# A change to a kernel

A Trainium2 kernel in Tile. Each change is traced through the code before it is run; then its result is given, and at the end why.

## The inputs

From the reference program:

~~~python
kernel_name = 'mk_adj_preln_d2_adj_128_7406d0'
~~~

The reference program's inputs, by name, type and shape:

~~~text
x: float32 [16, 1024, 128]
adj: float32 [16, 1024, 1024]
nodemask: int32 [16, 1024]
L0_gnn_Wq: float32 [128, 128]
L0_gnn_bq: float32 [128]
L0_gnn_Wk: float32 [128, 128]
L0_gnn_bk: float32 [128]
L0_gnn_Wv: float32 [128, 128]
L0_gnn_bv: float32 [128]
L0_gnn_Wo: float32 [128, 128]
L0_gnn_bo: float32 [128]
L1_gnn_Wr1: float32 [128, 128]
L1_gnn_Wx1: float32 [128, 128]
L1_gnn_b1: float32 [128]
L1_gnn_g1: float32 [128]
L1_gnn_be1: float32 [128]
L1_gnn_Wr2: float32 [128, 128]
L1_gnn_Wx2: float32 [128, 128]
L1_gnn_b2: float32 [128]
L1_gnn_g2: float32 [128]
L1_gnn_be2: float32 [128]
L1_gnn_Wr3: float32 [128, 128]
L1_gnn_Wx3: float32 [128, 128]
L1_gnn_b3: float32 [128]
L1_gnn_g3: float32 [128]
L1_gnn_be3: float32 [128]
L1_gnn_Wl: float32 [384, 128]
L1_gnn_bl: float32 [128]
~~~

## The kernel

This version passes the check below. Parts that the changes do not touch are left out, as marked.

~~~python
import math
from contextlib import ExitStack
from functools import partial
import concourse.bass as bass
import concourse.tile as tile
from concourse import mybir
from concourse.masks import make_identity, make_upper_triangular
from concourse._compat import with_exitstack
F32 = mybir.dt.float32
BF = mybir.dt.bfloat16
F32R = mybir.dt.float32r
F16 = mybir.dt.float16
# ... lines 13 to 19 left out
P = 128
# ... lines 21 to 24 left out
ROUNDS = 7
# ... lines 26 to 28 left out
def swept(ctx: ExitStack, tc: tile.TileContext, t: dict, out: bass.AP, flag: bass.AP):
    nc = tc.nc
    x, adj, nodemask = t["x"], t["adj"], t["nodemask"]
    B, N, D = x.shape
# ... lines 33 to 36 left out
    HN = N // 2
    const = ctx.enter_context(tc.tile_pool(name="const", bufs=1))
# ... lines 39 to 64 left out
    def biases():
# ... lines 66 to 74 left out
        for i in range(3):
            nc.vector.tensor_copy(pieces[i], vecs[i % 2])
            if i < 2:
                nc.vector.tensor_tensor(vecs[1 - i], vecs[i], pieces[i], ALU.subtract)
# ... lines 79 to 87 left out
    kill = const.tile([P, B, NB], F32, name="kill")
    mf = const.tile([P, B * NB], F32, name="mf")
    shared = ctx.enter_context(tc.tile_pool(name="shared", bufs=1))
    def edges(L, b, c, queue, where):
# ... lines 92 to 95 left out
        for h in range(2):
            mr = shared.tile([P, HB, HN], BF, name=f"mr_{L}_{b}_{c}_{h}", tag="mr", bufs=4)
            queue.dma_start(mr, mr_d[b][:, h * HB : (h + 1) * HB, c * HN : (c + 1) * HN])
            mrs.append(mr)
        return aT, mrs
    def masks(aT, mrs):
        def piece(h, j):
            part = aT[:, h * HB + j : h * HB + j + 2, :].rearrange("p j n -> p (j n)")
            nc.vector.scalar_tensor_tensor(
                part, mrs[h][:, j : j + 2, :].rearrange("p j n -> p (j n)"), 0.0, part, ALU.is_equal, ALU.mult
            )
        return [partial(piece, h, j) for h in range(2) for j in range(0, HB, 2)]
# ... lines 108 to 117 left out
    def first_part(p1):
        pool = p1.enter_context(tc.tile_pool(name="p1", bufs=2))
        one = p1.enter_context(tc.tile_pool(name="p1one", bufs=1))
        small = p1.enter_context(tc.tile_pool(name="p1small", bufs=4))
# ... lines 122 to 183 left out
        def node_masks():
# ... lines 185 to 190 left out
            nc.vector.tensor_scalar(
                kill.rearrange("p b k -> p (b k)"), mf, 0.0, -1e5, ALU.is_equal, ALU.mult
# ... lines 193 to 218 left out
        def layer_norm_relu(dst, src, name, lo=0, hi=NB):
# ... lines 220 to 229 left out
            nc.vector.tensor_tensor(apart, st[:, n, 1], st[:, n, 4], ALU.subtract)
# ... lines 231 to 244 left out
        def prepare(b):
            yield False
            xt = xts.pop(b)
# ... lines 248 to 256 left out
            def query_halves(c, g, ps):
                if g == 0:
                    qs.append(pool.tile([P, 2, 2, HN], F32R, name=f"q_{b}_{c}", tag="qM"))
                high, low = (qs[c][:, g, i, :] for i in range(2))
                bias = bqk[:, 1 + g, 0:1]
                nc.scalar.activation(high, ps, AF.Identity, bias=bias)
                yield
                nc.vector.scalar_tensor_tensor(low, ps, bias, high.bitcast(F32), ALU.add, ALU.subtract)
            def key_halves(c, g, ps):
                if g == 0:
                    ks.append(pool.tile([P, 2, HN], F32R, name=f"k_{b}_{c}", tag="kA", bufs=3))
                half = ks[c][:, g, :]
                nc.scalar.activation(half, ps, AF.Identity, bias=bqk[:, 3, g : g + 1], scale=low_rows)
                yield
                nc.vector.scalar_tensor_tensor(
                    half, ps, bqk[:, 1 + g, 1:2], half.bitcast(F32), ALU.add, ALU.subtract
                )
            def both_groups(name, halves, c, banks):
                for g, (at, then) in enumerate((("high", "low"), ("next step", None))):
# ... lines 276 to 333 left out
            else:
# ... lines 335 to 342 left out
                yield "half 1"
# ... lines 344 to 350 left out
            yield "half 0"
            yield True
            yield from query(1)
        def conclude(b, c, acc, xt):
# ... lines 355 to 357 left out
            for g in range(2):
                oT = small.tile([P, HN], F32, name=f"oT_{b}_{c}_{g}", tag="oT", bufs=2)
                nc.scalar.copy(oT, acc[g])
                oTs.append(oT)
            for g in range(2):
                yield True
                on = ps_m.tile([P, HB, 4, 32], F32, name=f"on_{b}_{c}_{g}", tag="m")
                for i in range(HB):
                    nc.tensor.transpose(
                        on[:, i, :, :].rearrange("p h d -> p (h d)"), oTs[g][:, i * P : (i + 1) * P], ident
                    )
                yield "evict by VectorE"
                rd = small.tile([P, HB, 4], F32, name=f"rd_{b}_{c}_{g}", tag="rd", bufs=2)
                nc.vector.reciprocal(rd.unsqueeze(3), on[:, :, :, HD : HD + 1])
                nc.vector.tensor_tensor(
                    cx[:, :, g::2, :], on[:, :, :, :HD], rd.unsqueeze(3).to_broadcast([P, HB, 4, HD]), ALU.mult
                )
                nc.gpsimd.tensor_copy(rden[:, 2 * b + c, :, 4 * g : 4 * g + 4], rd)
            yield True
            pc = ps_m.tile([P, 512], F32, name=f"pc_{b}_{c}", tag="m")
            for i in range(HB):
                nc.tensor.transpose(
                    pc[:, i * P : (i + 1) * P], cx[:, i, :, :].rearrange("p h d -> p (h d)"), ident
                )
            yield "evict"
            cxT = small.tile([P, HN], F32, name=f"cxT_{b}_{c}", tag="oT", bufs=2)
            nc.scalar.copy(cxT, pc)
            yield True
            pr = ps_m.tile([P, HB, D], F32, name=f"pr_{b}_{c}", tag="m")
            start_with(pr, 1)
            for i in range(HB):
                nc.tensor.matmul(
                    pr[:, i, :], cxT[:, i * P : (i + 1) * P], wts["Wo"], start=False, stop=(i == HB - 1)
                )
            yield "evict by VectorE"
            part = xt[:, c * HB : (c + 1) * HB, :]
            nc.vector.tensor_tensor(part, part, pr, ALU.add)
            if c == 1:
                yield False
                nc.sync.dma_start(x1_d[b], xt)
                yield from layer_norm_relu(xt, xt, f"b{b}")
                nc.sync.dma_start(h0_d[b], xt)
        def begin_sage():
            yield False
            load_weights(0)
            load_weights(1)
            yield False
            fetch_h0(0)
            fetch_h0(1)
            for i in range(2):
                ys.append(shared.tile([P, NB, D + 1], F32, name=f"y_{i}", tag="xin", bufs=3))
                nc.gpsimd.memset(ys[i][:, :, D:], 1.0)
            hT = shared.tile([P, N], F32, name="h_0_0", tag="ad", bufs=2)
            ready["sage"] = hT
            for what in (incoming_first, given):
                for c in range(2):
                    yield True
                    yield from what(0, 0, c, hT, "y")
        ready = {}
        made = {}
        first_rows = {}
        def fetch_first(b, queue):
# ... lines 420 to 425 stand in the diff
        def go_on_with(*kinds):
            for steps in beside[::-1] if kinds == ("first",) else beside:
                if steps[1] in kinds:
                    steps[1] = next(steps[0], None)
                    if steps[1] is None:
                        beside.remove(steps)
                    return True
        def attention():
            late = None
            def values(acc, v1, m, g, es, ws):
                for j in range(4):
                    nc.tensor.matmul(
                        acc[g][32 * j : 32 * j + 32, :], v1[:, m, (2 * j + g) * HW : (2 * j + g) * HW + 32],
                        ws[j // 2][:, j % 2, :], start=(m == 0), stop=False,
                    )
                for j in range(4):
                    nc.tensor.matmul(
                        acc[g][32 * j : 32 * j + 32, :], eps8,
                        es[j // 2][:, j % 2, :], start=False, stop=(m == NB - 1),
                    )
            def turn_over(i):
                if i >= len(turns):
                    return
                b, c, m = turns[i]
                a = tiles.pop(i)
                pa = ps_m.tile([P, 512], F32, name=f"pa_{b}_{c}_{m}", tag="m")
                for k in range(HB):
                    nc.tensor.transpose(pa[:, k * P : (k + 1) * P], a[:, k, :], ident)
                yield
                aT = pool.tile([P, 1, HN], F32, name=f"aT_{b}_{c}_{m}", tag="aT", bufs=3)
                nc.scalar.copy(aT[:, 0, :], pa)
                nc.sync.dma_start(aT_d[b][c][:, m, :], aT[:, 0, :])
                nomask = pool.tile([P, 4, HN], BF, name=f"nomask_{b}_{c}_{m}", tag="nomask", bufs=3)
                nc.scalar.activation(
                    nomask[:, 0, :], aT[:, 0, :], AF.Relu, bias=1.0, scale=-1e38, accum_out=zeros[:, i : i + 1]
                )
                for r in range(1, 4):
                    nc.sync.dma_start(nomask[: P - 32 * r, r, :], nomask[32 * r :, 0, :])
                    nc.sync.dma_start(nomask[P - 32 * r :, r, :], nomask[: 32 * r, 0, :])
                tiles[i] = (aT, nomask)
            first_turns = [turn_over(i) for i in range(2)]
            weights = turn_weights()
            next(first_turns[0])
            next(first_turns[0], None)
            rest = prepare(0)
            for step in rest:
                if step == "weights":
                    next(weights)
                elif step == "turn 1":
                    for _ in first_turns[1]:
                        pass
                elif step == "biases":
                    next(bias_pieces)
                elif 0 in ready:
                    beside.append([rest, step])
                    break
            load_x(1)
            load_x(2)
            def scores(i, g):
                if made.get("of") == (i, g):
# ... lines 486 to 492 left out
                    for q in range(2)
                ]
                for j in range(4):
                    for r in range(4):
                        rows, to = slice(32 * r, 32 * r + 32), 32 * ((r + j) % 4)
                        nc.tensor.matmul(
                            scs[j // 2][to : to + 32, j % 2, :], never[rows, rows], nomask[rows, j, :],
                            start=True, stop=False, tile_position=(32 * r, to),
                        )
                go_on_with("behind")
                for half in range(2):
                    for j in range(4):
                        rows = slice(32 * j, 32 * j + 32)
                        nc.tensor.matmul(
                            scs[j // 2][:, j % 2, :], ks[m // HB][rows, g, mm], qs[c][rows, g, half, :],
                            start=False, stop=(half == 1), tile_position=(32 * j, 0),
                        )
                made["of"], made["scores"] = (i, g), scs
                return scs
            for i, (b, c, m) in enumerate(turns):
                if m == 0:
                    if c == 0:
                        xt, _, _, v1 = ready[b]
                    acc = [ps_o.tile([P, HN], F32, name=f"acc_{b}_{c}_{g}", tag=f"acc{g}") for g in range(2)]
                    if c == 0 and b + 1 < B:
                        take_on(prepare(b + 1), len(beside))
                    if c == 1 and b + 1 == B:
                        take_on(begin_sage(), len(beside))
                if c == 1 and m == HB + 1:
                    load_x(b + 2)
                load(i + 3)
                aT = tiles[i][0]
                for g in range(2):
                    scs = scores(i, g)
                    go_on_with(f"half {c}")
                    held = go_on_with("next step") and taken["m"]
                    if g == 0:
                        go_on_with("first")
                        turning = turn_over(i + 2)
                        if not held:
                            next(turning, None)
                    else:
                        go_on_with(True)
                    es, ws = [], []
                    for q in range(2):
                        e = pool.tile([P, 2, HN], F32, name=f"e_{b}_{c}_{m}_{g}_{q}", tag="e", bufs=4)
                        nc.scalar.activation(e, scs[q], AF.Exp, scale=1.0 / math.sqrt(HD))
                        es.append(e)
                        if q == 0:
                            go_on_with("high")
                    if late:
                        values(*late)
                    elif g == 0:
                        go_on_with(True)
                    if g == 0 and held:
                        next(turning, None)
                    if (i, g) == (2, 0):
                        node_masks()
                    go_on_with("evict by VectorE")
                    for q in range(2):
# ... lines 553 to 558 stand in the diff
                    if m == 0 and g == 0 and i > 0:
                        take_on(conclude(*done), 1 if c == 0 else 0)
                        go_on_with(False)
                    go_on_with("evict")
                    if g == 0:
                        next(turning, None)
                    go_on_with(False)
                    if i + g + 1 < len(turns):
                        made["next"] = partial(scores, i + g, 1 - g)
                    yield
                tiles.pop(i)
                done = (b, c, acc, xt)
            values(*late)
            assert not beside
            ready["last"] = conclude(*done)
        upto = one.tile([P, P], BF, name="upto")
        make_upper_triangular(nc, upto, 1.0, diag=True)
        beyond = one.tile([P, P], BF, name="beyond")
        make_upper_triangular(nc, beyond, 1.0, diag=False)
        one_bf = one.tile([P, 1], BF, name="one_bf")
        nc.vector.memset(one_bf, 1.0)
        changed = one.tile([P, NB * B], F32, name="changed")
        MAGIC = 1.5 * 2.0**23
        def each(ap):
            return ap.unsqueeze(1).to_broadcast([P, B, P])
        def each_half(ap):
            return ap.unsqueeze(1).to_broadcast([P, B // 2, P])
        def twice(ap):
            return ap.unsqueeze(2).to_broadcast([P, B, 2])
        def over_rows(pairs):
            return pairs.unsqueeze(2).to_broadcast([P, B, P // 2, 2])
        def in_pairs(tile_):
            return tile_.rearrange("p b (i t) -> p b i t", t=2)
        def dilation():
            rks = [shared.tile([P, B // 2, N + 2], BF, name=f"rk{i}", tag=f"aT{i}") for i in range(2)]
            for rk in rks:
                nc.gpsimd.memset(rk[:, :, 0:2], 0)
            def rk(b, lo, hi):
                return rks[b // (B // 2)][:, b % (B // 2), lo:hi]
            blocks = {}
            def open_block(k):
                left = small.tile([P, B], F32, name=f"left_{k}", tag="left", bufs=2)
                right = signs[:, k, 1, :]
                if k == 0:
                    nc.vector.memset(left, 0.0)
                if k == NB - 1:
                    nc.vector.memset(right, 0.0)
                blocks[k] = (left, right, {}, {})
            def fetch(k, b):
                if k == 0:
                    if b not in first_rows:
                        fetch_first(b, nc.gpsimd)
                    blocks[0][2][b] = first_rows.pop(b)
                    return
                ad = shared.tile([P, N], F32, name=f"ad_{k}_{b}", tag="ad", bufs=2)
                nc.sync.dma_start(ad, adj[b, k * P : (k + 1) * P, :])
                blocks[k][2][b] = ad
            def read(k, b):
                ad = blocks[k][2].pop(b)
                n1 = (k + 1) * P
                if k == 0 and b % 2:
# ... lines 620 to 622 left out
                    ):
                        nc.vector.scalar_tensor_tensor(
                            part, of, 0.0, nothing.to_broadcast([P, of.shape[-1]]), ALU.add, ALU.not_equal,
# ... lines 626 to 633 left out
                        rk(b, 2 + n1, N + 2), ad[:, n1:], AF.Sign, accum_out=blocks[k][1][:, b : b + 1]
                    )
            def fetch_removed(k, b):
                if k > 0:
                    gl = shared.tile([P, N], BF, name=f"gl_{k}_{b}", tag="gl", bufs=2)
                    nc.sync.dma_start(gl[:, : k * P], mr_d[b][:, k, : k * P])
                    blocks[k][3][b] = gl
            def survive(k, b):
                if k > 0:
                    part = rk(b, 2, 2 + k * P)
                    nc.vector.scalar_tensor_tensor(
                        part, part, 0.0, blocks[k][3].pop(b)[:, : k * P], ALU.add, ALU.is_gt,
                        accum_out=blocks[k][0][:, b : b + 1],
                    )
            def last_two(k):
                for b in (B - 2, B - 1):
                    survive(k, b)
                    yield
            open_block(0)
            for b in range(4):
                fetch(0, b)
            for b in range(B):
                read(0, b)
                if b + 4 < B:
                    fetch(0, b + 4)
                yield 0.3, b % 2
            late = iter(())
            for k in range(NB):
                n0 = k * P
                n1 = n0 + P
                left, right = blocks[k][:2]
                dgs = [rks[i][:, :, 2 + n0 : 2 + n1] for i in range(2)]
                halves = [slice(0, B // 2), slice(B // 2, B)]
                up = shared.tile([P, B, P], F16, name=f"up_{k}", tag="mr", bufs=4)
                go_on = shared.tile([P, B, P], BF, name=f"go_on_{k}", tag="mr", bufs=4)
                nc.gpsimd.memset(go_on, 1.0)
                nc.gpsimd.memset(go_on[:, :, 0:1], 0.0)
                for dg, hb in zip(dgs, halves):
                    nc.vector.tensor_tensor(up[:, hb, :], dg, each_half(upto), ALU.mult)
                nc.vector.tensor_scalar(up[:, :, 0:1], up[:, :, 0:1], 1024.0, None, ALU.add)
                next(late, None)
                yield 1.3, 1
                w = shared.tile([P, B, P], F16, name=f"w_{k}", tag="mr", bufs=4)
                pd = None
                for hb in halves:
                    nc.vector.tensor_tensor_scan(
                        w[:, hb, :].rearrange("p b i -> p (b i)"),
                        go_on[:, hb, :].rearrange("p b i -> p (b i)"),
                        up[:, hb, :].rearrange("p b i -> p (b i)"),
                        0.0, ALU.mult, ALU.add,
                    )
                    next(late, None)
                    yield 2.3, 1
                for _ in late:
                    pass
                valid = shared.tile([P, B, P], BF, name=f"valid_{k}", tag="mr", bufs=4)
                cs = small.tile([P, 6, B], F32, name=f"cs_{k}", tag="cs", bufs=2)
                total, most, half, onw, last1, prev = (cs[:, i, :] for i in range(6))
                for c, hb in enumerate(halves):
                    pd = ps_d.tile([P, B // 2, P], BF, name=f"pd_{k}_{c}", tag="d")
# ... lines 694 to 711 stand in the diff
                    taken["d"] = False
                    yield 0.7, 1 - c
                nc.vector.tensor_tensor(valid, valid, each(beyond), ALU.mult)
                yield 1.2, 1
                nc.vector.tensor_tensor(w, w, valid, ALU.mult)
                yield 1.3, 1
                final = shared.tile([P, B, P], BF, name=f"final_{k}", tag="mr", bufs=4)
                nc.vector.tensor_tensor(in_pairs(final), in_pairs(w), over_rows(end16), ALU.is_equal)
                yield 1.3, 1
                hit = shared.tile([P, B, P], BF, name=f"hit_{k}", tag="mr", bufs=4)
# ... lines 722 to 736 stand in the diff
                            nc.vector.tensor_tensor(mosts, most, rest, ALU.subtract)
                            nc.vector.scalar_tensor_tensor(mids, rest, 0.5, half, ALU.mult, ALU.add)
                        nc.vector.tensor_tensor(num, mosts, gone[:, :B], ALU.subtract)
# ... lines 740 to 761 stand in the diff
                    if r in full:
                        for b in range(B):
                            g = gone[:, B + b : B + b + 1]
                            nc.tensor.matmul(g, valid[:, b, :], vb[:, 0, b, 0:1], start=True, stop=False)
                            nc.tensor.matmul(g, final[:, b, :], vb[:, 1, b, 0:1], start=False, stop=True)
                th = small.tile([P, 5, B], F32, name=f"th_{k}", tag="th", bufs=2)
                num, at_odd, off, allof, at_even = (th[:, i, :] for i in range(5))
                high = v[:, 3, :]
# ... lines 770 to 784 stand in the diff
                nc.vector.tensor_tensor(in_pairs(final), in_pairs(final), over_rows(vb[:, 1]), ALU.mult)
                yield 1.3, 1
                nc.vector.tensor_tensor(valid, valid, final, ALU.add)
                nc.vector.tensor_tensor(hit, hit, valid, ALU.add)
                yield 2.5, 1
                for c, hb in enumerate(halves):
                    pd = ps_d.tile([P, B // 2, P], BF, name=f"pr_{k}_{c}", tag="d")
                    for b in range(B // 2):
                        nc.tensor.transpose(pd[:, b, :], hit[:, c * B // 2 + b, :], ident_bf)
                    taken["d"] = True
                    yield 0.0, 1
                    nc.vector.tensor_tensor(dgs[c], dgs[c], pd, ALU.subtract)
                    taken["d"] = False
                    yield 0.7, (1 if c == 0 else "A")
                more = k + 1 < NB
                if more:
                    open_block(k + 1)
                wrs, gms, ers, ets, pairs = {}, {}, {}, {}, {}
                def known(b):
                    if k > 0 and b < B:
                        gms[b] = shared.tile([P, N], BF, name=f"gm_{k}_{b}", tag="gm", bufs=2)
                        nc.sync.dma_start(gms[b][:, :n0], mr_d[b][:, k, :n0])
                known(0)
                for i in range(B + 2):
                    b = i
                    if b < B:
                        row = rk(b, 0, N + 2)
                        nc.vector.tensor_tensor_scan(
                            pair_sums[b % 2], row[:, 0::2], row[:, 1::2], 0.0, ALU.add, ALU.add
                        )
                    b = i - 2
                    if 0 <= b:
                        pe = ps_d.tile([P, NB, P], BF, name=f"pe_{k}_{b}", tag="d")
                        for j in range(NB):
                            nc.tensor.transpose(pe[:, j, :], ers[b][:, j * P : (j + 1) * P], ident_bf)
                        ets[b] = pool.tile([P, NB, P], BF, name=f"et_{k}_{b}", tag="et", bufs=2)
                        nc.scalar.copy(ets[b], pe)
                    yield (1.3 if i < B else 0.0), "B"
                    b = i
                    if b < B:
                        pairs[b] = shared.tile([P, 2, N], BF, name=f"pair_{k}_{b}", tag="mr", bufs=4)
                        wrs[b] = pairs[b][:, 0, :].bitcast(F16)
                        for t, at in enumerate((at_even, at_odd)):
                            nc.scalar.activation(
                                wrs[b][:, t::2], pair_sums[b % 2][:, t : t + HN], AF.Abs,
                                bias=at[:, b : b + 1], scale=2.0,
                            )
                    b = i - 1
                    if 0 <= b < B:
                        er = ers[b] = pairs.pop(b)[:, 1, :]
                        nc.vector.tensor_scalar(
                            er, wrs.pop(b), off[:, b : b + 1], allof[:, b : b + 1], ALU.is_equal, ALU.max
                        )
                        nc.vector.tensor_tensor(er, er, rk(b, 2, N + 2), ALU.mult)
                        if k > 0:
                            nc.vector.tensor_tensor(er[:, :n0], er[:, :n0], gms.pop(b)[:, :n0], ALU.max)
                    known(i + 1)
                    b = i - 2
                    if 0 <= b:
                        if more:
                            read(k + 1, b)
                        er, et = ers.pop(b), ets.pop(b)
                        nc.vector.tensor_tensor(er[:, n0:n1], er[:, n0:n1], et[:, k, :], ALU.max)
                        nc.sync.dma_start(mr_d[b][:, k, :n1], er[:, :n1])
                        if k > 0:
                            nc.sync.dma_start(mr_d[b][:, :k, n0:n1], et[:, :k, :])
                        if more:
                            nc.sync.dma_start(mr_d[b][:, k + 1 :, n0:n1], et[:, k + 1 :, :])
                            if b >= 2:
                                survive(k + 1, b - 2)
                            fetch_removed(k + 1, b)
                    if more and i < B:
                        fetch(k + 1, i)
# ... lines 858 to 864 stand in the diff
            spent, when, ended, counting = 0.0, 0, n_att, []
            for i, _ in enumerate(attention()):
                if when == 1 or when == "AB"[i % 2]:
                    when = 0
                while when == 0 and spent < total * (i + 16) / n_att:
                    if counting:
                        made["next"]()
                    cost, when, *counting = next(todo, (total, 0))
                    spent += cost
                    if cost == total:
                        ended = i
                if i == ended + 2:
                    for c in range(2):
                        ahead[c] = edges(0, 0, c, nc.gpsimd, shared)
                if i + 2 >= n_att:
                    pieces = masks(*ahead[0])
                    for piece in pieces[:2] if i + 2 == n_att else pieces[2:]:
                        piece()
            for _ in todo:
                pass
            return ready["sage"], ready["last"]
        def judge(sample):
            still = small.tile([P, 3], F32, name="still", bufs=1)
            nc.vector.tensor_reduce(still[:, 0:1], changed, AX.X, ALU.add)
            rd = rden.rearrange("p a i h -> p (a i h)")
            fits = pool.tile([P, B * NB * H], F32, name="fits", tag="kA", bufs=3)
            nc.vector.tensor_scalar(fits, rd, 1e25, None, ALU.is_le)
            nc.vector.scalar_tensor_tensor(
                fits, rd, 1e-30, fits, ALU.is_ge, ALU.mult, accum_out=still[:, 1:2]
            )
            nc.vector.tensor_scalar(still[:, 1:2], still[:, 1:2], -1.0, float(B * NB * H), ALU.mult, ALU.add)
            nc.vector.tensor_tensor(still[:, 0:1], still[:, 0:1], still[:, 1:2], ALU.add)
            nc.vector.tensor_reduce(still[:, 1:2], signs, AX.XYZ, ALU.add)
            nc.vector.tensor_reduce(still[:, 2:3], zeros, AX.X, ALU.add)
            nc.vector.tensor_tensor(still[:, 1:2], still[:, 1:2], still[:, 2:3], ALU.add)
            nc.vector.tensor_scalar(still[:, 1:2], still[:, 1:2], -float(B * NB * N), None, ALU.add)
            rounded = small.tile([P, 2, D], F32R, name="rounded", tag="oT", bufs=2)
            nc.scalar.copy(rounded[:, 0], sample)
            nc.vector.tensor_copy(rounded[:, 1], sample)
            words = rounded.bitcast(F32)
            nc.vector.scalar_tensor_tensor(
                words[:, 0], words[:, 0], 0.0, words[:, 1], ALU.add, ALU.not_equal, accum_out=still[:, 2:3]
            )
            nc.vector.tensor_tensor(still[:, 0:1], still[:, 0:1], still[:, 2:3], ALU.add)
            pf = ps_m.tile([P, 512], F32, name="pf", tag="m")
            nc.tensor.matmul(pf[:, :2], ones, still[:, 0:2], start=True, stop=True)
            bad = small.tile([1, 2], F32, name="bad", bufs=1)
            nc.vector.tensor_scalar(bad, pf[:1, :2], 0.0, None, ALU.not_equal)
            nc.vector.tensor_tensor(flag, bad[:, 0:1], bad[:, 1:2], ALU.max)
        return beside_attention, judge
    banks = {"n": (ps_d, "d"), "o": (ps_o, "acc0"), "t": (ps_o, "acc1"), "y": (ps_m, "m")}
    def bank(name, tag):
        if tag == "g":
            return ps_s.tile([P, 2, 512], F32, name=name, tag="sc")[:, 0, :]
        where, tag = banks[tag]
        return where.tile([P, 512], F32, name=name, tag=tag)
    places = [("Wr1", "Wx1", "Wr2", "Wx2"), ("Wr3", "Wx3", "Wl0", "Wl1"), ("Wl2", "bl")]
    wts = {}
    def load_weights(i):
        w4 = shared.tile([P, 4, D], F32, name=f"weights_{i}", tag="gl" if i < 2 else "gm", bufs=2)
# ... lines 925 to 934 left out
    def sums_so_far(L, b):
        prev = shared.tile([P, NB, D], F32, name=f"acc_{L}_{b}", tag="s", bufs=2)
        nc.gpsimd.dma_start(prev, x1_d[b] if L == 0 else acc_d[0][b])
        return prev
    def add_bias(b, prev):
# ... lines 940 to 946 left out
        nc.vector.tensor_tensor(prev, prev, tb, ALU.add)
        yield
    def output_part(L, b, c, hT, prev, tag):
        py = bank(f"py_{L}_{b}_{c}", tag).rearrange("p (k d) -> p k d", d=D)
# ... lines 951 to 955 left out
        for i in range(HB):
            k = k0 + i
            nc.vector.scalar_tensor_tensor(
                prev[:, k, :], py[:, i, :], mf2[:, b * NB + k : b * NB + k + 1], prev[:, k, :],
                ALU.mult, ALU.add,
            )
        if c == 1:
            nc.gpsimd.dma_start(acc_d[L][b], prev)
# ... lines 964 to 1063 left out
    def move_in():
        late["pool"] = ctx.enter_context(tc.tile_pool(name="p2", bufs=2))
        fetch(3)
        for b in range(B):
            hTs.append(late["pool"].tile([P, N], F32, name=f"hT{b}", bufs=1))
        late["small"] = ctx.enter_context(tc.tile_pool(name="p2small", bufs=3))
# ... lines 1070 to 1081 left out
    ):
# ... lines 1083 to 1086 left out
        for L in range(3):
# ... lines 1088 to 1096 left out
            for b in range(B):
# ... lines 1098 to 1100 left out
                prev = sums_so_far(L - 1, b) if L > 0 else None
                for c in range(2):
# ... lines 1103 to 1106 left out
                    if c == 0 and more:
                        beside[0] = partial(incoming, L, b + 1, 0, hTn, affine)
                        beside[1] = partial(incoming, L, b + 1, 1, hTn, affine)
# ... lines 1110 to 1113 left out
                    if c == 1 and L > 0:
                        at_end = b + 2 >= B
                        parts = [output_part(L - 1, b, h, hT, prev, held.pop(0) if at_end else "y") for h in range(2)]
                        if at_end:
                            last_parts += parts
                        else:
                            beside[1] = partial(whole, parts[0])
                            beside[2] = partial(whole, parts[1])
                    biased = add_bias(b, prev) if c == 0 and L == 1 else None
# ... lines 1123 to 1125 left out
                    this = nodes(L, b, c, hT, ahead.pop(i)[0])
# ... lines 1127 to 1202 left out
        for i in range(B // 4):
# ... lines 1204 to 1206 left out
            outs.append(tile_)
# ... lines 1208 to 1213 left out
        def products(b):
# ... lines 1215 to 1219 left out
            hT = hs.pop(b)
# ... lines 1221 to 1244 left out
        before = None
# ... lines 1246 to 1262 left out
def walked(ctx: ExitStack, tc: tile.TileContext, t: dict, out: bass.AP):
    nc = tc.nc
    x, adj, nodemask = t["x"], t["adj"], t["nodemask"]
    B, N, D = x.shape
# ... lines 1267 to 1270 left out
    HN = N // 2
    NTRI = tri(NB)
    const = ctx.enter_context(tc.tile_pool(name="g_const", bufs=1))
# ... lines 1274 to 1297 left out
    kill = const.tile([B, N], BF, name="kill")
    mf = const.tile([P, B * NB], F32, name="mf")
    with ExitStack() as p1:
        pool = p1.enter_context(tc.tile_pool(name="g_p1", bufs=2))
        one = p1.enter_context(tc.tile_pool(name="g_p1one", bufs=1))
        small = p1.enter_context(tc.tile_pool(name="g_p1small", bufs=4))
# ... lines 1304 to 1309 left out
        nc.vector.tensor_scalar(kill, nm_i, 0.0, -1e5, ALU.is_equal, ALU.mult)
# ... lines 1311 to 1336 left out
        def layer_norm_relu(dst, src, name):
# ... lines 1338 to 1340 left out
            nc.vector.tensor_tensor(dst, src, last(st[:, 0, :], D), ALU.subtract)
# ... lines 1342 to 1349 left out
        def attention():
            for b in range(B):
# ... lines 1352 to 1390 left out
                for k in range(NB):
# ... lines 1392 to 1394 left out
                    nc.vector.tensor_scalar(nomask, at, 0.0, -BIG, ALU.is_equal, ALU.mult)
# ... lines 1396 to 1459 left out
        def dilation():
            dg = one.tile([B, P, P + 2], U8, name="dg")
            nc.vector.memset(dg, 0)
            for k in range(NB):
# ... lines 1464 to 1470 left out
                for b in range(B):
                    ad = pool.tile([P, N], F32, name=f"ad_{k}_{b}", tag="rows", bufs=3)
                    nc.sync.dma_start(ad, adj[b, n0:n1, :])
                    if k > 0:
                        nc.vector.scalar_tensor_tensor(
                            rk[:, b, 1 : 1 + n0], ad[:, :n0], 0.0, mtri[b][:, low],
                            ALU.is_gt, ALU.is_gt, accum_out=cnt[:, 0, b : b + 1],
                        )
                    nc.vector.tensor_scalar(
                        rk[:, b, 1 + n0 : 1 + n1], ad[:, n0:n1], 0.0, None, ALU.is_gt
                    )
                    if n1 < N:
                        nc.vector.tensor_scalar(
                            rk[:, b, 1 + n1 :], ad[:, n1:], 0.0, None, ALU.is_gt, ALU.add,
# ... lines 1485 to 1491 left out
                left = small.tile([B, P], F32, name=f"left_{k}", tag="left", bufs=2)
                nc.vector.tensor_scalar(left, pc[:B, :P], 2.0, 1.0, ALU.mult, ALU.add)
                right = small.tile([B, P], F32, name=f"right_{k}", tag="right", bufs=2)
                nc.vector.scalar_tensor_tensor(
                    right, pc[:B, P : 2 * P], -6.25, kill[:, n0:n1], ALU.add, ALU.add
                )
                th = small.tile([B, 3, P], F32, name=f"th_{k}", tag="th", bufs=2)
                for n in range(P):
                    w = small.tile([B, P + 1], F32, name=f"w_{k}_{n}", tag="w", bufs=2)
                    nc.vector.tensor_tensor_scan(
                        w, dg[:, n, 0 : P + 1], dg[:, n, 1 : P + 2], left[:, n : n + 1], ALU.add, ALU.add
                    )
                    z = small.tile([B, 1], F32, name=f"z_{k}_{n}", tag="z")
                    nc.vector.tensor_scalar(
                        z, w[:, P : P + 1], 0.5, right[:, n : n + 1], ALU.mult, ALU.add
                    )
                    y = small.tile([B, 1], F32, name=f"y_{k}_{n}", tag="y")
                    nc.vector.tensor_scalar(
                        y, z, float(2**24 + 6), float(2**24), ALU.add, ALU.subtract
                    )
                    t1, t2, ta = (th[:, i, n : n + 1] for i in range(3))
                    nc.vector.scalar_tensor_tensor(t1, z, 4.75, y, ALU.is_gt, ALU.mult)
                    nc.vector.tensor_scalar(t2, y, 2.0, None, ALU.mult)
                    nc.vector.scalar_tensor_tensor(ta, z, 0.05, z, ALU.mult, ALU.mult)
                    if n + 1 < P:
                        col = dg[:, n + 1 :, n + 1]
                        wn = w[:, n + 1 : P]
                        nc.vector.scalar_tensor_tensor(col, wn, t1, col, ALU.not_equal, ALU.mult)
                        nc.vector.scalar_tensor_tensor(col, wn, t2, col, ALU.not_equal, ALU.mult)
# ... lines 1521 to 1531 left out
                for b in range(B):
# ... lines 1533 to 1537 left out
                    if k > 0:
                        m = mtri[b][:, low]
                        nc.vector.scalar_tensor_tensor(m, rk[:, b, 1 : 1 + n0], ta, m, ALU.is_ge, ALU.max)
                        nc.vector.scalar_tensor_tensor(m, wr[:, :n0], t1, m, ALU.is_equal, ALU.max)
                        nc.vector.scalar_tensor_tensor(m, wr[:, :n0], t2, m, ALU.is_equal, ALU.max)
# ... lines 1543 to 1545 left out
                    nc.vector.scalar_tensor_tensor(eh, wr[:, n0:], t1, eh, ALU.is_equal, ALU.max)
                    nc.vector.scalar_tensor_tensor(eh, wr[:, n0:], t2, eh, ALU.is_equal, ALU.max)
# ... lines 1548 to 1559 left out
        for i, _ in enumerate(attention()):
            while done * n_att < (i + 1) * n_dil:
# ... lines 1562 to 1565 left out
    const = ctx.enter_context(tc.tile_pool(name="g_const2", bufs=1))
# ... lines 1567 to 1582 left out
    small = ctx.enter_context(tc.tile_pool(name="g_p2small", bufs=3))
    ps = ctx.enter_context(tc.tile_pool(name="g_p2ps", bufs=1, space=PSUM))
    hs = [None] * B
    def dilated(b, c):
        aT = pool.tile([P, NB, HN], F32, name=f"aT0_{b}_{c}", tag="aT", bufs=3)
        for i in range(c * HB, (c + 1) * HB):
# ... lines 1589 to 1592 left out
            if i + 1 < NB:
# ... lines 1594 to 1598 left out
                nc.vector.scalar_tensor_tensor(
                    ad[:, n1:], pm[:, i + 1 :, :].rearrange("p j n -> p (j n)"), 0.0, ad[:, n1:],
                    ALU.is_equal, ALU.mult, accum_out=deg[:, at, 1:2],
                )
            nc.vector.scalar_tensor_tensor(
                ad[:, :n1], mtri[b][:, tri(i) * P : tri(i + 1) * P], 0.0, ad[:, :n1],
                ALU.is_equal, ALU.mult, accum_out=deg[:, at, 0:1],
# ... lines 1606 to 1621 left out
    def output_part(L, b, hT):
        prev = pool.tile([P, NB, D], F32, name=f"acc_{L}_{b}", tag="acc")
        nc.sync.dma_start(prev, x1_d[b] if L == 0 else acc_d[L - 1][b])
        cols = slice(b * NB, (b + 1) * NB)
        if L == 0:
            tb = pool.tile([P, NB, D], F32, name=f"tb_{b}", tag="h0in")
            nc.gpsimd.tensor_tensor(tb, mid(bl_bc, NB), last(mf[:, cols], D), ALU.mult)
            nc.gpsimd.tensor_tensor(prev, prev, tb, ALU.add)
        for c in range(2):
# ... lines 1631 to 1637 left out
            part = prev[:, c * HB : (c + 1) * HB, :]
            nc.gpsimd.tensor_tensor(part, part, yt, ALU.add)
        if L == 2:
            nc.sync.dma_start(out[b].rearrange("(k p) d -> p k d", p=P), prev)
        else:
            nc.sync.dma_start(acc_d[L][b], prev)
# ... lines 1644 to 1650 left out
    for L in range(3):
        wr, wx, bias = wts[f"Wr{L + 1}"], wts[f"Wx{L + 1}"], vec[f"b{L + 1}"]
        psum_m = ps.tile([P, HB * D], F32, name=f"psum_m{L}", tag="stat")
        for b in range(B):
# ... lines 1655 to 1665 left out
            else:
                aTs = []
                for c in range(2):
                    aT = pool.tile([P, NB, HN], F32, name=f"aT_{L}_{b}_{c}", tag="aT", bufs=3)
                    nc.sync.dma_start(aT, adjT_d[b][c])
                    aTs.append(aT)
# ... lines 1672 to 1719 left out
        for b in range(B):
            nc.vector.tensor_tensor(hs[b], hs[b], mid(mean, NB), ALU.subtract)
# ... lines 1722 to 1765 left out
~~~

## The check

Each version is built for the chip and then run in the instruction-level simulator with its race detector on. The run must end, and the outputs must be finite and agree with the reference within bounds. A version can fail by a data race, a semaphore race, a deadlock, NaN or inf, wrong values, a read of memory that it has not written, or a refusal by the build. The simulator fills memory that was never written with NaN and refuses most reads of bytes that still belong to an earlier tile. Tile gives a tile its slot at its first write; tiles of one tag take their slots in the order in which the code first writes them, while other ready work may be reordered; a deadlock over slots is found when the kernel is built. The race detector takes semaphore waits and drains, with what follows from them, as order. Queue order serves between TensorE's matmuls and transposes, except in the row-tile case below; on another engine it does not order a compute instruction's write after an earlier compute instruction's read, whatever the distance. It also counts as data races, when nothing orders them, two engines on one PSUM bank and 32-partition quadrant, reads included; two matmuls from different row tiles of one tiling mode into one bank and quadrant; and two Pool instructions in which different Q7 cores both read or both write the same 16 partitions, the cores being counted from each operand's start partition. A wait on an engine's compute instruction covers its earlier compute instructions. Most reads of SBUF or PSUM bytes last written under another tensor's name are refused, padding included.

## Change 1, to the kernel above

~~~diff
--- before.py
+++ after.py
@@ -420,6 +420,7 @@
             first_rows[b] = shared.tile([P, N], F32, name=f"ad_0_{b}", tag="mr", bufs=4)
             queue.dma_start(first_rows[b], adj[b, :P, :])
         beside = []
+        amid = []
         taken = {"d": False, "m": False}
         def take_on(steps, at):
             beside.insert(at, [steps, next(steps)])
@@ -553,6 +554,8 @@
                         w = pool.tile([P, 2, HN], F32, name=f"w_{b}_{c}_{m}_{g}_{q}", tag="w", bufs=4)
                         nc.vector.tensor_tensor(w, es[q], aT.to_broadcast([P, 2, HN]), ALU.mult)
                         ws.append(w)
+                        while q == 0 and amid:
+                            amid.pop()()
                         if q == 0:
                             go_on_with("low")
                     late = (acc, v1, m, g, es, ws)
@@ -694,18 +697,18 @@
                     for b in range(B // 2):
                         nc.tensor.transpose(pd[:, b, :], dgs[c][:, b, :], ident_bf)
                     if c == 0:
-                        nc.vector.tensor_scalar(onw, w[:, :, P - 1], 1024.0, None, ALU.subtract)
+                        nc.gpsimd.tensor_scalar(onw, w[:, :, P - 1], 1024.0, None, ALU.subtract)
                         for dg, of in zip(dgs, halves):
                             nc.vector.tensor_reduce(last1[:, of], dg, AX.X, ALU.add)
                     else:
-                        nc.vector.tensor_tensor(total, left, right, ALU.add)
-                        nc.vector.tensor_tensor(total, total, last1, ALU.add)
-                        nc.vector.tensor_tensor(most, total, kill[:, :, k], ALU.add)
-                        nc.vector.tensor_tensor(onw, onw, right, ALU.add)
-                        nc.vector.scalar_tensor_tensor(half, total, -0.5, onw, ALU.mult, ALU.add)
-                        nc.vector.tensor_scalar(half, half, 0.25, None, ALU.add)
+                        nc.gpsimd.tensor_tensor(total, left, right, ALU.add)
+                        nc.gpsimd.tensor_tensor(total, total, last1, ALU.add)
+                        nc.gpsimd.tensor_tensor(most, total, kill[:, :, k], ALU.add)
+                        nc.gpsimd.tensor_tensor(onw, onw, right, ALU.add)
+                        nc.gpsimd.scalar_tensor_tensor(half, total, -0.5, onw, ALU.mult, ALU.add)
+                        nc.gpsimd.tensor_scalar(half, half, 0.25, None, ALU.add)
                         end16 = small.tile([P, B, 2], F16, name=f"end16_{k}", tag="at16", bufs=2)
-                        nc.vector.tensor_scalar(end16, twice(onw), 1024.0, None, ALU.add)
+                        nc.gpsimd.tensor_scalar(end16, twice(onw), 1024.0, None, ALU.add)
                     taken["d"] = True
                     yield (2.5 if c == 0 else 1.4), 1
                     nc.vector.tensor_tensor(valid[:, hb, :], pd, up[:, hb, :], ALU.mult)
@@ -722,15 +725,15 @@
                 gone = vb = None
                 parts = small.tile([P, 2, B], F32, name=f"parts_{k}", tag="parts", bufs=2)
                 mosts, mids = parts[:, 0, :], parts[:, 1, :]
-                nc.vector.tensor_copy(mosts, most)
-                nc.vector.tensor_copy(mids, half)
+                nc.gpsimd.tensor_copy(mosts, most)
+                nc.gpsimd.tensor_copy(mids, half)
                 full = {2, ROUNDS - 1} if k < 5 else {0, 2, 4, ROUNDS - 1} if k == 5 else set(range(ROUNDS))
                 for r in range(ROUNDS):
                     v = small.tile([P, 5, B], F32, name=f"v_{k}_{r}", tag="v", bufs=2)
                     num, y, c, high, lost = (v[:, i, :] for i in range(5))
                     if gone is None:
-                        nc.vector.tensor_copy(num, most)
-                        nc.vector.tensor_copy(y, half)
+                        nc.gpsimd.tensor_copy(num, most)
+                        nc.gpsimd.tensor_copy(y, half)
                     else:
                         if r - 1 in full:
                             rest = gone[:, B : 2 * B]
@@ -740,22 +743,25 @@
                         nc.vector.scalar_tensor_tensor(y, gone[:, :B], 0.5, mids, ALU.mult, ALU.add)
                     taken["d"] = False
                     if r == ROUNDS - 1:
-                        nc.vector.tensor_copy(prev, num)
-                    nc.vector.tensor_scalar(c, y, MAGIC, MAGIC - 5120.0, ALU.add, ALU.subtract)
-                    nc.vector.tensor_scalar(high, num, 10.5, None, ALU.is_gt)
+                        nc.gpsimd.tensor_copy(prev, num)
+                    nc.gpsimd.tensor_scalar(c, y, MAGIC, MAGIC - 5120.0, ALU.add, ALU.subtract)
+                    nc.gpsimd.tensor_scalar(high, num, 10.5, None, ALU.is_gt)
                     at16 = small.tile([P, B, 2], F16, name=f"at16_{k}_{r}", tag="at16", bufs=2)
-                    nc.vector.scalar_tensor_tensor(at16, twice(high), -4096.0, twice(c), ALU.mult, ALU.add)
+                    nc.gpsimd.scalar_tensor_tensor(at16, twice(high), -4096.0, twice(c), ALU.mult, ALU.add)
                     if r in full:
                         vb = small.tile([P, 2, B, 2], BF, name=f"vb_{k}_{r}", tag="vb", bufs=2)
-                        nc.vector.scalar_tensor_tensor(
+                        nc.gpsimd.scalar_tensor_tensor(
                             vb[:, 0], twice(num), 1.5, twice(high), ALU.is_gt, ALU.subtract
                         )
-                        nc.vector.scalar_tensor_tensor(c, y, 5120.0, c, ALU.add, ALU.is_gt)
-                        nc.vector.tensor_tensor(vb[:, 1], twice(c), twice(high), ALU.mult)
-                    yield (1.6 if r in full else 1.0), (1 if r in (1, 3) else 0)
-                    nc.vector.tensor_tensor(in_pairs(hit), in_pairs(w), over_rows(at16), ALU.is_equal)
+                        nc.gpsimd.scalar_tensor_tensor(c, y, 5120.0, c, ALU.add, ALU.is_gt)
+                        nc.gpsimd.tensor_tensor(vb[:, 1], twice(c), twice(high), ALU.mult)
+                    amid.append(
+                        partial(nc.vector.tensor_tensor, in_pairs(hit), in_pairs(w), over_rows(at16), ALU.is_equal)
+                    )
                     taken["d"] = True
-                    yield 1.3, 1, "counts"
+                    yield (2.0 if r in full else 1.7), 1, "counts"
+                    while amid:
+                        amid.pop()()
                     gone = ps_d.tile([P, 512], F32, name=f"gone_{k}_{r}", tag="d")
                     for b in range(B):
                         nc.tensor.matmul(gone[:, b : b + 1], hit[:, b, :], one_bf, start=True, stop=True)
@@ -770,15 +776,15 @@
                 nc.vector.tensor_tensor(mosts, most, gone[:, B : 2 * B], ALU.subtract)
                 nc.vector.tensor_tensor(num, mosts, gone[:, :B], ALU.subtract)
                 taken["d"] = False
-                nc.vector.tensor_tensor(changed[:, k * B : (k + 1) * B], num, prev, ALU.not_equal)
-                nc.vector.tensor_scalar(high, num, 10.5, None, ALU.is_gt)
-                nc.vector.scalar_tensor_tensor(allof, num, 1.5, high, ALU.is_gt, ALU.subtract)
-                nc.vector.tensor_scalar(num, num, 0.5, 0.25, ALU.mult, ALU.add)
-                nc.vector.tensor_scalar(num, num, MAGIC, MAGIC, ALU.add, ALU.subtract)
-                nc.vector.tensor_scalar(at_odd, num, -3.0, None, ALU.mult)
-                nc.vector.tensor_scalar(at_even, num, -3.0, 2.0, ALU.mult, ALU.add)
-                nc.vector.scalar_tensor_tensor(off, num, 1.0, high, ALU.add, ALU.mult)
-                nc.vector.tensor_scalar(off, off, -1.0, None, ALU.add)
+                nc.gpsimd.tensor_tensor(changed[:, k * B : (k + 1) * B], num, prev, ALU.not_equal)
+                nc.gpsimd.tensor_scalar(high, num, 10.5, None, ALU.is_gt)
+                nc.gpsimd.scalar_tensor_tensor(allof, num, 1.5, high, ALU.is_gt, ALU.subtract)
+                nc.gpsimd.tensor_scalar(num, num, 0.5, 0.25, ALU.mult, ALU.add)
+                nc.gpsimd.tensor_scalar(num, num, MAGIC, MAGIC, ALU.add, ALU.subtract)
+                nc.gpsimd.tensor_scalar(at_odd, num, -3.0, None, ALU.mult)
+                nc.gpsimd.tensor_scalar(at_even, num, -3.0, 2.0, ALU.mult, ALU.add)
+                nc.gpsimd.scalar_tensor_tensor(off, num, 1.0, high, ALU.add, ALU.mult)
+                nc.gpsimd.tensor_scalar(off, off, -1.0, None, ALU.add)
                 yield 2.0, 1
                 nc.vector.tensor_tensor(in_pairs(valid), in_pairs(valid), over_rows(vb[:, 0]), ALU.mult)
                 yield 1.3, 1
@@ -858,7 +864,7 @@
                     yield (2.9 if i < B else 1.2), ("A" if i < B + 1 else 1)
                 late = last_two(k + 1) if more else iter(())
         def beside_attention():
-            block = 1.3 + 4.6 + 3.9 + 1.4 + 1.2 + 2.6 + ROUNDS * 2.5 + 2.0 + 5.1 + 1.4 + B * 4.2 + 2.4
+            block = 1.3 + 4.6 + 3.9 + 1.4 + 1.2 + 2.6 + ROUNDS * 1.9 + 2.0 + 5.1 + 1.4 + B * 4.2 + 2.4
             total = B * 0.3 + NB * block
             n_att = 2 * B * 2 * NB
             todo = dilation()
~~~

### Trace

1. The diff, hunk by hunk.
 - Hunk 1 adds the Python list `amid`.
 - Hunk 2 makes `attention` run the entries of `amid` after the first `w` multiply (q == 0) of each step.
 - Hunk 3 moves the block sums (`onw`, `total`, `most`, `half`, `end16`) to GpSimd. The tiles are `cs` and the tag `at16`.
 - Hunk 4 moves the first copies into `mosts`, `mids`, `num` and `y`.
 - Hunk 5 moves `prev`, `c`, `high`, `at16` and `vb`. It also defers the `hit` comparison (tag `mr`) into `amid` and merges two yields into one.
 - Hunk 6 moves the final thresholds (`changed`, `th`, `high`).
 - Hunk 7 changes the per-round cost in `block` from 2.5 to 1.9.

2. Does any moved instruction touch PSUM? The Trainium skill's PSUM page states that GpSimd can neither read nor write it. Around the moved instructions the dilation's PSUM tiles are `pd` and `gone`.
 - The reads of `gone` are `mosts = most - rest`, `mids` from `rest`, `num = mosts - gone[:, :B]`, `y` from `gone[:, :B]`, and after the loop the two subtractions before `taken["d"] = False`. Each of these stays `nc.vector`. The multiply and the subtraction that read `pd` stay there too.
 - Moved operands come from `cs`, `parts`, `v`, `th`, `vb`, `at16`, `changed` and `kill`, whose pools are `small`, `one` and `const`, and from `left` (`small`), `right` (`signs`) and `w` (`shared`).
 - The allocation of `signs` is left out. `nc.vector.memset(right, 0.0)` and the accumulator outputs into it do not settle its memory, but its lifetime across all NB blocks and its read in `judge` fit a constant SBUF tile. No moved operand is shown to be in PSUM.

3. Are the operand forms usable on GpSimd? All moved operands have P partitions starting at 0, with free-axis slices or zero-step broadcasts such as `twice(high)`, and dtypes F32, F16 or BF. No moved instruction has an accumulator output, and none works across partitions. The GPSIMD page of the Trainium skill describes ordinary elementwise work in which core k serves partitions 16k to 16k+15. It does not list `scalar_tensor_tensor` separately, so the support of that form remains an open risk; nothing printed contradicts it.

4. Do consecutive Pool instructions race? An example is the chain `total = left + right`, `total += last1`, `most = total + kill`. Every operand starts at partition 0, so each 16-partition group is read and written by the same core in each instruction, and the chain's own reads after writes run through one tile, for which the framework makes the waits. Reads after writes across Pool and VectorE run through tiles, for which the framework makes the waits. `last1` is written by VectorE in the c == 0 trip and read by Pool in the c == 1 trip, in that program order. `onw` and `last1` share the `cs` tile but occupy different bytes. The later `w = w * valid` on VectorE overwrites bytes that Pool read for `onw`; that is a tracked write after read on one tile, and the cross-engine wait comes with it.

5. Can the deferred `hit` run late or with the wrong operands? `partial(nc.vector.tensor_tensor, in_pairs(hit), in_pairs(w), over_rows(at16), ...)` evaluates its arguments when it is made, so later rebinding of `at16` cannot alter it, and `w` is the dilation's own tile.
 - Round 0: `at16_k_0` is written on Pool, the partial is appended, and the yield gives (cost, 1, "counts"). The driver leaves its `while` because `when` is 1. The next attention step writes its `w` for q == 0 and pops `amid`, which emits `hit`. The driver then calls `made["next"]()` and resumes. The second `while amid` finds nothing, and the matmuls read `hit`.
 - Round 3 behaves the same.
 - Round 6: after resumption the `gone` matmuls and, since `ROUNDS - 1` is in `full`, the `vb` matmuls follow. Should no attention step have popped the entry, the generator's own loop pops it before the matmuls. `hit` is always written before it is read in that round.

6. Does deferral disturb the slots of tag `mr`, bufs=4? In a block the first writes come in the order `up`/`go_on`, `w`, `valid`, `final`, `hit`. `go_on` is last read by the scans and `up` by the `valid` multiply. That leaves `w`, `valid`, `final` and `hit` as four live tiles. The printed attention code writes no other `mr` tile between `final` and the popped `hit`; the pair tiles come after the block's subtraction of `hit`. The `edges` tiles are fetched only after `ended`. The four slots suffice.

7. Does tag `at16`, bufs=2, cycle on itself? The sequence is `end16`, `at16_k_0`, `at16_k_1`. `end16` is last read when `final` is made, before round 0. `at16_k_1` takes that slot. `at16_k_2` takes the slot of round 0, whose deferred `hit` was emitted before round 1 began. For `v`, the round r buffer replaces that of r-2, and each `vb` replaces the one two before it; their readers are all earlier in the code. No wait points forward.

8. Can PE, VectorE and Pool wait in a ring? `hit` waits for Pool's `at16`, Pool's `at16` waits for VectorE's `num` and `y`, and those wait for the previous `gone`, which waits for the previous `hit`. Every edge points to an earlier instruction. Scores issued between `hit` and the `gone` matmuls use other PSUM tiles.

9. Does merging the yields starve other work? Now `taken["d"]` goes False and back to True without a yield, so at each round's yield it is True. Who tests it stands in left-out lines of `both_groups` and `prepare`. There are seven such steps per block, and it is False at the yields right after each write of `valid`, around `final` and after the thresholds, so work that avoids the bank has other times. The rounds formerly took nine steps with `when` equal to 1 (seven plus r = 1 and 3) and now take seven. The dilation is therefore not pushed later.

10. Is the cost sum consistent? For k < 5 the rounds cost 2·2.0 + 5·1.7 = 12.5 against 7·1.9 = 13.3; with all seven rounds full they cost 14.0. The yields pace issue. A pacing error alone cannot drop instructions.

11. Are values preserved? The operations and constants are unchanged, with the same output dtypes. `MAGIC` is added and subtracted in F32 in the same order. `prev` copies `num` in the last round before the final comparison, as before. `changed` is written for each block before `judge` reduces it.

12. Weighing: no certain fault was found. The riskiest new access is the deferred `hit` before the `gone` matmuls, closed by `while amid: amid.pop()()` ahead of them. What remains is whether the builder takes the three-operand form on GpSimd, and bank choices in unseen lines. The forecast is that the version passes, with a build refusal as the leading alternative.

Verdict before the run: it passes the check (chance of passing: 72 in 100).

### Result

The version was refused by the build.

~~~text
ValueError: I-1305: Engine Pool is invalid for TensorScalarPtr instruction. Must be DVE. A scalar_tensor_tensor runs only on the Vector engine (DVE), and the compiler refuses the program. Use nc.vector.scalar_tensor_tensor
  line 1751, in adj_attention_then_dilated_sage: swept(tc, t, out, flag)
  line 1090, in swept: hT, last_rows = attend()
  line 878, in beside_attention: cost, when, *counting = next(todo, (total, 0))
  line 708, in dilation: nc.gpsimd.scalar_tensor_tensor(half, total, -0.5, onw, ALU.mult, ALU.add)
~~~

## Trying a fix

The message says that `scalar_tensor_tensor` becomes a TensorScalarPtr instruction, which must be on DVE; engine Pool is invalid. Its last frame is the `half` line of the block sums. Change 1 moved that line from `nc.vector` to `nc.gpsimd`, and it is the first call of that form that the dilation reaches: the Pool calls before it are `tensor_scalar` on `onw` and `tensor_tensor` on `total`, `most` and `onw`, and the message names none of them. Step 3 left the support of the form open and did not settle it. The change moved the same form in five more places: `at16`, `vb[:, 0]`, the second `c`, `allof` and `off`. This repair issues these six on VectorE; the other moved instructions and the deferred `hit` can stay. Splitting each into two Pool instructions would need scratch tiles and could alter the instruction sequence for no need.

~~~diff
--- before.py
+++ after.py
@@ -706,5 +706,5 @@
                         nc.gpsimd.tensor_tensor(most, total, kill[:, :, k], ALU.add)
                         nc.gpsimd.tensor_tensor(onw, onw, right, ALU.add)
-                        nc.gpsimd.scalar_tensor_tensor(half, total, -0.5, onw, ALU.mult, ALU.add)
+                        nc.vector.scalar_tensor_tensor(half, total, -0.5, onw, ALU.mult, ALU.add)
                         nc.gpsimd.tensor_scalar(half, half, 0.25, None, ALU.add)
                         end16 = small.tile([P, B, 2], F16, name=f"end16_{k}", tag="at16", bufs=2)
@@ -748,11 +748,11 @@
                     nc.gpsimd.tensor_scalar(high, num, 10.5, None, ALU.is_gt)
                     at16 = small.tile([P, B, 2], F16, name=f"at16_{k}_{r}", tag="at16", bufs=2)
-                    nc.gpsimd.scalar_tensor_tensor(at16, twice(high), -4096.0, twice(c), ALU.mult, ALU.add)
+                    nc.vector.scalar_tensor_tensor(at16, twice(high), -4096.0, twice(c), ALU.mult, ALU.add)
                     if r in full:
                         vb = small.tile([P, 2, B, 2], BF, name=f"vb_{k}_{r}", tag="vb", bufs=2)
-                        nc.gpsimd.scalar_tensor_tensor(
+                        nc.vector.scalar_tensor_tensor(
                             vb[:, 0], twice(num), 1.5, twice(high), ALU.is_gt, ALU.subtract
                         )
-                        nc.gpsimd.scalar_tensor_tensor(c, y, 5120.0, c, ALU.add, ALU.is_gt)
+                        nc.vector.scalar_tensor_tensor(c, y, 5120.0, c, ALU.add, ALU.is_gt)
                         nc.gpsimd.tensor_tensor(vb[:, 1], twice(c), twice(high), ALU.mult)
                     amid.append(
@@ -779,10 +779,10 @@
                 nc.gpsimd.tensor_tensor(changed[:, k * B : (k + 1) * B], num, prev, ALU.not_equal)
                 nc.gpsimd.tensor_scalar(high, num, 10.5, None, ALU.is_gt)
-                nc.gpsimd.scalar_tensor_tensor(allof, num, 1.5, high, ALU.is_gt, ALU.subtract)
+                nc.vector.scalar_tensor_tensor(allof, num, 1.5, high, ALU.is_gt, ALU.subtract)
                 nc.gpsimd.tensor_scalar(num, num, 0.5, 0.25, ALU.mult, ALU.add)
                 nc.gpsimd.tensor_scalar(num, num, MAGIC, MAGIC, ALU.add, ALU.subtract)
                 nc.gpsimd.tensor_scalar(at_odd, num, -3.0, None, ALU.mult)
                 nc.gpsimd.tensor_scalar(at_even, num, -3.0, 2.0, ALU.mult, ALU.add)
-                nc.gpsimd.scalar_tensor_tensor(off, num, 1.0, high, ALU.add, ALU.mult)
+                nc.vector.scalar_tensor_tensor(off, num, 1.0, high, ALU.add, ALU.mult)
                 nc.gpsimd.tensor_scalar(off, off, -1.0, None, ALU.add)
                 yield 2.0, 1
~~~

All six `scalar_tensor_tensor` calls that the change moved are back on VectorE, so no printed call of that form remains on Pool. No tile, slot or constant changes. The new Pool-to-VectorE crossings, such as `c` to `at16` and `off` back to Pool, run through tracked tiles and point to earlier instructions. The first refusal may hide another, over a comparison on Pool, or a fault of the merged yields in left-out lines. A pass is still the likelier result. Chance of passing: 73 in 100.

The patched version was refused by the build.

~~~text
AssertionError: tensor_tensor on nc.gpsimd: not_equal with in0 dt.float32, in1 dt.float32 and out dt.float32 has no Pool-engine datapath: with a floating-point out the Pool engine runs only pow, or add, subtract and mult on floating-point inputs (neuron-cc: NCC_IBIR766 "the Pool engine only supports pow/add/subtract/mult for float TensorTensor", or NCC_IXCG966 / NCC_IXCG083 when in0 is a 32- or 64-bit integer); use nc.vector.tensor_tensor
  line 1751, in adj_attention_then_dilated_sage: swept(tc, t, out, flag)
  line 1090, in swept: hT, last_rows = attend()
  line 878, in beside_attention: cost, when, *counting = next(todo, (total, 0))
  line 779, in dilation: nc.gpsimd.tensor_tensor(changed[:, k * B : (k + 1) * B], num, prev, ALU.not_equal)
~~~

### A second try, on top of the first

The first fault is gone, and one that it hid now shows: the build passed the block sums and all rounds of the first block and stopped in the final thresholds. The message names the `tensor_tensor` that writes `changed` from `num` and `prev` with `ALU.not_equal`. Both inputs and the output are float32, and for a floating-point output the Pool engine has only pow, add, subtract and mult. Change 1 moved that comparison from `nc.vector`. The other `tensor_tensor` calls moved to Pool are the additions into `total`, `most` and `onw` and the multiply into `vb[:, 1]`, all allowed by the message. The moved `is_gt` on `high` is a `tensor_scalar`, and the same form was accepted in the rounds. A repair has to issue only the `changed` comparison on VectorE; the first patch stays.

~~~diff
--- before.py
+++ after.py
@@ -777,5 +777,5 @@
                 nc.vector.tensor_tensor(num, mosts, gone[:, :B], ALU.subtract)
                 taken["d"] = False
-                nc.gpsimd.tensor_tensor(changed[:, k * B : (k + 1) * B], num, prev, ALU.not_equal)
+                nc.vector.tensor_tensor(changed[:, k * B : (k + 1) * B], num, prev, ALU.not_equal)
                 nc.gpsimd.tensor_scalar(high, num, 10.5, None, ALU.is_gt)
                 nc.vector.scalar_tensor_tensor(allof, num, 1.5, high, ALU.is_gt, ALU.subtract)
~~~

The comparison is back on the engine that the message asks for, and no other moved `tensor_tensor` uses a comparison. It reads `prev` from Pool and `num` before Pool halves it in place; both orders are tracked on tiles, the second as a write after a read. The remaining threshold lines on Pool are `tensor_scalar` forms close to those already accepted. What could still fail is unseen so far: the simulator run, with races, and the bank choices of left-out lines under the merged yields. Chance of passing: 77 in 100.

The patched version passed the check.

The run confirms that the build takes the remaining Pool lines and that the check passes; the patched version was not run on a chip. Together the patches cure both refusals, without a run for each moved line alone. Given up is Pool's share of seven instructions. "The Pool calls before it are" omits the `memset` calls, and "would need scratch tiles" is false: `half` can be built in place, and `v` has the slice `lost`. For the second `c`, the comparison of its two float tensors is an operation that the second message refuses in a Pool `tensor_tensor`.

## Why change 1 failed

The first rule is the message's own: a `scalar_tensor_tensor` runs only on the Vector engine. Before the change, `nc.vector` on each of the six calls protected them; no data, slot or order is involved.

The second rule also comes from a message. A `tensor_tensor` on Pool with a floating-point output has only pow, or add, subtract and mult on floating-point inputs. The comparison into `changed` was on `nc.vector` too. The build stopped at the first refusal before it reached this line, so the second fault did not show. A `tensor_scalar` with `ALU.is_gt` is not bound by it: the build accepted that form for `high` on Pool. The test therefore takes the instruction kind and the operation together.

On a chip. The build refuses this version, so no program exists and nothing reaches a chip.

The trace in hindsight. Step 3 fell short. It left the support of `scalar_tensor_tensor` as "an open risk; nothing printed contradicts it", and step 12 forecast a pass with that question open. It named the risk, but let ordinary partitions and dtypes and a missing accumulator stand in for a test of the instruction kind. It did not ask about the operation at all, and so missed `ALU.not_equal` in the `tensor_tensor` of `changed`.

The printed code gave a warning, though no proof. Every printed `scalar_tensor_tensor` of the passing kernel is on `nc.vector`, while its printed Pool compute is `memset`, `tensor_copy` and `tensor_tensor`, the last with add and mult only. `tensor_scalar` is not printed on Pool there either, and the build accepted it, so absence alone settles nothing. Still, the six calls of an unsettled form were the greatest risk; step 12 kept a build refusal only as the leading alternative.

Step 6 gives the order of first writes as `up`/`go_on`; `go_on` is written first, by its memset. Its finding of enough slots is unaffected. The recounts of steps 9 and 10 hold.

To carry over. When a change moves compute from `nc.vector` to `nc.gpsimd`, check each instruction kind together with its operation for legality on Pool, apart from its operands: `scalar_tensor_tensor` is refused there, and so is a `tensor_tensor` with a floating-point output whose operation is not pow, or add, subtract or mult on floating-point inputs (here `ALU.not_equal`), while `tensor_scalar` with `ALU.is_gt` and float `tensor_tensor` with add or mult were accepted.
